# A change to a kernel

A Trainium2 kernel in raw Bass. Each change is traced through the code before it is run; then its result is given, and at the end why.

## The inputs

From the reference program:

~~~python
kernel_name = 'mk_prb_d2_jaxref_r8_6e8930'
~~~

The reference program's inputs, by name, type and shape:

~~~text
L0_attn_x: float32 [4, 512, 128]
L0_attn_wq: float32 [128, 128]
L0_attn_wk: float32 [128, 128]
L0_attn_wv: float32 [128, 128]
L0_attn_wa: float32 [128, 256]
L0_attn_wg: float32 [128, 128]
L0_attn_wo: float32 [128, 128]
L0_attn_rms_scale: float32 [128]
L0_ffn_wqkv: float32 [24, 128]
L0_ffn_w1: float32 [8, 704, 128]
L0_ffn_w2: float32 [8, 128, 352]
L1_attn_A_log: float32 [128, 16]
L1_attn_B_mat: float32 [128, 16]
L1_attn_C_mat: float32 [128, 16]
L1_attn_D_vec: float32 [128]
L1_attn_W_dt: float32 [128, 128]
L1_attn_b_dt: float32 [128]
L1_ffn_router_w: float32 [128, 64]
L1_ffn_router_b: float32 [64]
L1_ffn_w1: float32 [64, 128, 32]
L1_ffn_b1: float32 [64, 32]
L1_ffn_w2: float32 [64, 32, 128]
L1_ffn_b2: float32 [64, 128]
L1_ffn_sw1: float32 [2, 128, 256]
L1_ffn_sb1: float32 [2, 256]
L1_ffn_sw2: float32 [2, 256, 128]
L1_ffn_sb2: float32 [2, 128]
~~~

## The kernel

This version passes the check below. Parts that the changes do not touch are left out, as marked.

~~~python
import math
from contextlib import ExitStack
import concourse.bass as bass
from concourse import mybir
ALU = mybir.AluOpType
ACT = mybir.ActivationFunctionType
AX = mybir.AxisListType.X
F32 = mybir.dt.float32
F32R = mybir.dt.float32r
BF16 = mybir.dt.bfloat16
P = 128
TB = 512
ROUND_TURN = 1.5 * 2.0 ** 10
ROUND_INT = 1.5 * 2.0 ** 23
V_RMS, V_D, V_BDT, V_SB2, V_SB1, V_B1 = 0, 1, 2, 3, 5, 9
N_VEC = 25
class Chain:
    def __init__(self, eng, sem, at=0):
        self.eng, self.sem, self.base, self.n = eng, sem, at, 0
    def __call__(self, ins):
        ins.then_inc(self.sem, 1)
        self.n += 1
        self.wait()
    def wait(self):
        self.eng.wait_ge(self.sem, self.base + self.n)
def program(nc, x, wq, wk, wv, wa, wg, wo, rms_scale, wqkv, w1, w2, A_log, B_mat, C_mat, D_vec, W_dt, b_dt,
            router_w, router_b, rw1, rb1, rw2, rb2, sw1, sb1, sw2, sb2, out):
    NB, T, D = x.shape
    NTOK = NB * T
    NT = NTOK // P
    TPB = TB // P
    E0, F2, _ = w1.shape
    F = F2 // 2
    FT = [(s, min(P, F - s)) for s in range(0, F, P)]
    NF = len(FT)
# ... lines 36 to 39 left out
    ES, _, HS = sw1.shape
# ... lines 41 to 47 left out
    with ExitStack() as ctx:
        def sb(name, shape, dt=F32):
            return ctx.enter_context(nc.sbuf_tensor(name, shape, dt))
        def sem(name):
            return ctx.enter_context(nc.semaphore(name))
        ident = sb("ident", [P, P])
        sel = sb("sel", [P, NG * P], BF16)
        earlier = sb("earlier", [P, E0, E0])
        ones = sb("ones", [P, TB])
        half_pi = sb("half_pi", [P, 1])
# ... lines 58 to 95 left out
        score0 = sb("score0", [P, NT, E0])
        e_raw1 = [sb(f"e_raw1_{j}", [P, 2 * NF, P]) for j in range(2)]
        e_raw2 = [sb(f"e_raw2_{j}", [P, F]) for j in range(2)]
# ... lines 99 to 109 stand in the diff
        win_t = sb("win_t", [P, NTOK])
        cwt = sb("cwt", [P, TB])
        cw_b2 = sb("cw_b2", [E1, 2, TB])
        cw_hm = sb("cw_hm", [P, NTOK], BF16)
        cw_l = sb("cw_l", [P, NTOK], BF16)
        cw_mid = sb("cw_mid", [P, TB], BF16)
        g_raw1 = [sb(f"g_raw1_{j}", [P, GE, H1]) for j in range(2)]
# ... lines 117 to 123 stand in the diff
        g_in = [sem(f"g_in{j}") for j in range(2)]
        g_w2_in = [sem(f"g_w2_in{j}") for j in range(2)]
        dve_own, act_own, pool_own = sem("dve_own"), sem("act_own"), sem("pool_own")
        out_done = sem("out_done")
        consts_ready = sem("consts_ready")
        var_ready, root_ready = sem("var_ready"), sem("root_ready")
        tok_ready = sem("tok_ready")
        small_turned, small_copied = sem("small_turned"), sem("small_copied")
        weights_split = sem("weights_split")
# ... lines 133 to 139 stand in the diff
        u_ready = sem("u_ready")
        dt_made, sp_exp, sp_poly, win_ready = sem("dt_made"), sem("sp_exp"), sem("sp_poly"), sem("win_ready")
        logits_made, r1_arg, r1_exp = sem("logits_made"), sem("r1_arg"), sem("r1_exp")
        cw_ready, cw_turned, cw_copied, cw_split = sem("cw_ready"), sem("cw_turned"), sem("cw_copied"), sem("cw_split")
        sh_made, sh_silu, sh_used, b2_used = sem("sh_made"), sem("sh_silu"), sem("sh_used"), sem("b2_used")
        g_split, h_made, cwx_made = sem("g_split"), sem("h_made"), sem("cwx_made")
        tanh_done, c1_done, hid_done, g_out = sem("tanh_done"), sem("c1_done"), sem("hid_done"), sem("g_out")
        decay_ready, scanned, weighted, y_added = sem("decay_ready"), sem("scanned"), sem("weighted"), sem("y_added")
        y_done, sum_ready, sum_turned, x2_ready = (
            sem("y_done"), sem("sum_ready"), sem("sum_turned"), sem("x2_ready"))
# ... lines 150 to 153 left out
        def blk(buf, b):
            return buf[:, b * TB:(b + 1) * TB]
        act_passed, pool_passed = sem("act_passed"), sem("pool_passed")
        NBLK = NB
# ... lines 158 to 175 stand in the diff
            def load_expert(e, j):
                for half in range(2):
                    r0 = half * F
                    sp.dma_start(e_raw1[j][:, half * NF:half * NF + 2, :],
                                 w1[e, r0:r0 + 2 * P, :].rearrange("... (c p) d -> ... p c d", p=P)
                                 ).then_inc(e_in[j], 16)
                    sp.dma_start(e_raw1[j][0:FT[2][1], half * NF + 2, :],
                                 w1[e, r0 + 2 * P:r0 + F, :]).then_inc(e_in[j], 16)
                sp.dma_start(e_raw2[j][:, :], w2[e, :, :]).then_inc(e_in[j], 16)
# ... lines 185 to 193 left out
            for b in range(NB):
                sp.dma_start(res[:, b * TPB:(b + 1) * TPB, :], x_v[:, b * TPB:(b + 1) * TPB, :]).then_inc(x_in[b], 16)
                if b == 0:
                    sp.dma_start(turn_raw[0:3 * E0, 0, :], wqkv).then_inc(turn_in, 16)
                    sp.dma_start(turn_raw[:, 1, :], W_dt).then_inc(turn_in, 16)
                    sp.dma_start(vec_raw[V_RMS:V_RMS + 1, :], row(rms_scale)).then_inc(turn_in, 16)
                    sp.dma_start(vec_raw[V_D:V_D + 1, :], row(D_vec)).then_inc(turn_in, 16)
                    sp.dma_start(vec_raw[V_BDT:V_BDT + 1, :], row(b_dt)).then_inc(turn_in, 16)
                    sp.dma_start(vec_raw[V_SB2:V_SB2 + ES, :], sb2).then_inc(turn_in, 16)
# ... lines 203 to 207 left out
            for n, w in enumerate((wk, wv, None, None, wg, wq)):
                if w is not None:
                    sp.dma_start(proj_raw[:, n, :], w).then_inc(proj_in, 16)
            sp.dma_start(proj_raw[:, 2:4, :], wa.rearrange("d (c h) -> d c h", h=P)).then_inc(proj_in, 16)
            sp.dma_start(wo_sb[:, :], wo).then_inc(proj_in, 16)
            load_expert(1, 1)
            sp.dma_start(rout_raw[:, :], router_w).then_inc(late_in, 16)
            sp.dma_start(rbias[:, :], row(router_b).to_broadcast([P, E1])).then_inc(late_in, 16)
            sp.dma_start(sw1_raw[:, :, :], sw1.rearrange("e d h -> d e h")).then_inc(late_in, 16)
            sp.dma_start(sw2_sb[:, :, :], sw2.rearrange("e (c h) d -> h (e c) d", h=P)).then_inc(late_in, 16)
            sp.dma_start(b2_sb[:, :], rb2).then_inc(late_in, 16)
            for n, w in enumerate((A_log, B_mat, C_mat)):
                sp.dma_start(ssm_raw[:, n, :], w).then_inc(late_in, 16)
# ... lines 221 to 232 stand in the diff
                    load_group_w1(i * GPI + GPI + j, j)
                for j in range(GPI):
                    sp.wait_ge(g_out, i * GSTEPS + (j + 1) * NBLK + 2)
                    load_group_w2(i * GPI + GPI + j, j)
            for b in range(NB):
                sp.wait_ge(x2_ready, b + 1)
                sp.dma_start(out_v[:, b * TPB:(b + 1) * TPB, :], res[:, b * TPB:(b + 1) * TPB, :]
                             ).then_inc(out_done, 16)
            sp.wait_ge(out_done, 16 * NB)
        @block.gpsimd
        def _(pool):
            own = Chain(pool, pool_own)
            own(pool.memset(ident[:, :], 0.0))
            own(pool.affine_select(out=ident[:, :], in_=ident[:, :], compare_op=ALU.not_equal, fill=1.0,
                                   base=0, pattern=[[-1, P]], channel_multiplier=1))
            pool.nop().then_inc(consts_ready, 1)
            own(pool.memset(earlier[:, :, :], 0.0))
            own(pool.affine_select(out=earlier[:, :, :], in_=earlier[:, :, :], compare_op=ALU.is_ge, fill=1.0,
# ... lines 251 to 256 stand in the diff
                own(pool.tensor_tensor(lo, src, hi.bitcast(F32), ALU.subtract))
            pool.wait_ge(proj_in, 16 * 6)
            split(proj_raw[:, :, :], proj_hi[:, :, :], proj_lo[:, :, :])
            pool.nop().then_inc(weights_split, 1)
            own(pool.memset(sel[:, :], 0.0))
            sel_v = sel[:, :].rearrange("p (c h) -> p c h", h=H1)
            for first in (0, E1):
# ... lines 264 to 269 stand in the diff
            own(pool.tensor_tensor(ssm_cb[:, :], ssm_raw[:, 1, :], ssm_raw[:, 2, :], ALU.mult))
            pool.nop().then_inc(weights_split, 1)
            def split_group(j):
                split(g_raw1[j][:, :, :].rearrange("p e h -> p (e h)"), g_hi[j][:, :], g_lo[j][:, :])
                pool.nop().then_inc(g_split, 1)
# ... lines 275 to 280 stand in the diff
                own(pool.tensor_scalar(p[:, :], e[:, :], -1.0 / 4, 1.0 / 3, ALU.mult, ALU.add))
                own(pool.tensor_tensor(p[:, :], p[:, :], e[:, :], ALU.mult))
                own(pool.tensor_scalar(p[:, :], p[:, :], 1.0, -1.0 / 2, ALU.mult, ALU.add))
                own(pool.tensor_tensor(p[:, :], p[:, :], e[:, :], ALU.mult))
                own(pool.tensor_scalar(p[:, :], p[:, :], 1.0, 1.0, ALU.mult, ALU.add))
                own(pool.tensor_tensor(p[:, :], p[:, :], e[:, :], ALU.mult))
# ... lines 287 to 293 stand in the diff
                    j, tb = divmod(s, NBLK)
                    pool.wait_ge(weighted, i * GSTEPS + s + 1 + RING)
                    pool.nop().then_inc(pool_passed, 1)
                    own(pool.tensor_tensor(blk(y_t, tb), blk(y_t, tb), term_ring[s % 2][:, :], ALU.add))
                    pool.nop().then_inc(y_added, 1)
                    if s % NBLK == NBLK - 1 and not last:
                        pool.wait_ge(g_in[j], i * 16 + 32)
                        pool.wait_ge(h_made, i * GSTEPS + (j + 1) * NBLK)
                        own_split(own, j)
            def own_split(own, j):
                src = g_raw1[j][:, :, :].rearrange("p e h -> p (e h)")
                pool.nop().then_inc(pool_passed, 1)
                own(pool.tensor_scalar(g_hi[j][:, :], src, 1.0, 0.0, ALU.mult, ALU.add))
                own(pool.tensor_tensor(g_lo[j][:, :], src, g_hi[j][:, :].bitcast(F32), ALU.subtract))
                pool.nop().then_inc(g_split, 1)
            pool.nop().then_inc(y_added, 2)
            with pool.Fori(0, NG // GPI - 1) as i:
                turn(i, False)
            turn(NG // GPI - 1, True)
            pool.nop().then_inc(y_done, 1)
        @block.scalar
        def _(act):
            act.wait_ge(var_ready, 1)
            act.activation(nrm[:, 1, :], nrm[:, 0, :], ACT.Sqrt).then_inc(root_ready, 1)
            act.wait_ge(var_ready, 2)
            act.activation(nrm[:, 4, :], nrm[:, 3, :], ACT.Sqrt).then_inc(root_ready, 1)
# ... lines 320 to 343 stand in the diff
                    act.activation(pair[:, :, :], pair[:, :, :], ACT.Exp).then_inc(r0_exp, 1)
                else:
# ... lines 346 to 410 stand in the diff
            for b in range(NBLK):
                e, l, _ = softplus_bufs[b]
                act.wait_ge(dt_made, b + 1)
                own(act.activation(blk(dt_t, b), ps[4 + b][:, :], ACT.Identity, bias=vec_t[:, V_BDT:V_BDT + 1]))
                own(act.activation(e[:, :], blk(dt_t, b), ACT.Abs))
                own(act.activation(e[:, :], e[:, :], ACT.Exp, scale=-1.0))
                own(act.activation(l[:, :], e[:, :], ACT.Ln, bias=1.0))
                act.nop().then_inc(sp_exp, 1)
            for c in range(NSH * NBLK):
                k, tb = divmod(c, NBLK)
# ... lines 421 to 426 left out
                act.activation(hid[:, c % 2, 2, :], ps[2 + c % 2][:, :], ACT.Silu,
                               bias=vec_t[:, V_SB1 + k:V_SB1 + k + 1]).then_inc(sh_silu, 1)
# ... lines 429 to 436 left out
            def decay(i, s):
                act.wait_ge(scanned, i * GSTEPS + s + 1)
                act.nop().then_inc(act_passed, 1)
                act.activation(decay_ring[s % RING][:, :], blk(dt_t, s % NBLK), ACT.Exp,
                               scale=ssm_a[:, bass.ds(i * GPI + s // NBLK, 1)]).then_inc(decay_ready, 1)
            def group_turn(i, last):
                for s in range(GSTEPS):
# ... lines 444 to 447 left out
                    act.activation(sil[:, s % 2, :], ps[s % 2][:, :], ACT.Tanh, scale=0.5,
                                   bias=b1_half[:, bass.ds(g, 1)]).then_inc(tanh_done, 1)
# ... lines 450 to 456 left out
                    act.activation(term_ring[s % 2][:, :], state_ring[s % RING][:, :], ACT.Copy,
                                   scale=ssm_cb[:, bass.ds(g, 1)]).then_inc(weighted, 1)
# ... lines 459 to 465 left out
        def _(dve):
# ... lines 467 to 493 left out
            for t in range(NT):
                dve.tensor_scalar(xr_tok[:, t, :], res[:, t, :], mv[:, t, 0:1], nrm[:, 5, t:t + 1],
                                  ALU.subtract, ALU.mult).then_inc(tok_ready, 1)
# ... lines 497 to 504 left out
            own(dve.tensor_tensor(sb2_sum[:, :], vec_t[:, V_SB2:V_SB2 + 1], vec_t[:, V_SB2 + 1:V_SB2 + 2], ALU.add))
            dve.nop().then_inc(small_copied, 1)
            for b in range(NBLK):
                dve.wait_ge(hi_ready, b + 1)
                dve.tensor_tensor(blk(xn_lo, b), ps[b][:, :], blk(xn_hi, b).bitcast(F32), ALU.subtract
                                  ).then_inc(lo_ready, 1)
            dve.wait_ge(qkv_made, 1)
            own(dve.tensor_copy(qkv[:, :, :].rearrange("p t c -> p (t c)"), ps[0][:, 0:NT * 3 * E0]))
            dve.nop().then_inc(qkv_copied, 1)
            for b in range(NBLK):
# ... lines 515 to 527 stand in the diff
                return a[:, :, None, :].to_broadcast([P, NT, E0, E0])
            pr = pair[:, :, :].rearrange("p t (e j) -> p t e j", j=E0)
            pr2 = pair2[:, :, :].rearrange("p t (e j) -> p t e j", j=E0)
# ... lines 531 to 534 left out
            own(dve.tensor_tensor(pr, pr, over_e(den), ALU.subtract))
            dve.nop().then_inc(r0_arg, 1)
# ... lines 537 to 544 left out
            dve.wait_ge(consts_ready, 2)
# ... lines 546 to 550 left out
            own(dve.tensor_tensor(ex, lg, rrow[:, 0, :, None].to_broadcast([P, NT, E0]), ALU.subtract))
            dve.nop().then_inc(r0_arg, 1)
            dve.wait_ge(r0_exp, 2)
            own(dve.tensor_tensor(ex, ex, rank, ALU.mult))
            own(dve.tensor_reduce(rrow[:, 1, :], ex, AX, ALU.add))
            own(dve.reciprocal(rrow[:, 2, :], rrow[:, 1, :]))
            own(dve.tensor_tensor(score0[:, :, :], ex, rrow[:, 2, :, None].to_broadcast([P, NT, E0]), ALU.mult))
            dve.nop().then_inc(gated, 2)
            dve.nop().then_inc(o_added, 2)
# ... lines 560 to 624 stand in the diff
                        r = res[:, bass.ds(i * TPB, TPB), :].rearrange("p t d -> p (t d)")
                        att(dve.tensor_tensor(r, r, ps[6][:, :], ALU.add))
                def add_output(o):
                    j, tb = divmod(o, NBLK)
                    dve.wait_ge(o_made, i * OUTS + o + 3)
                    dve.wait_ge(o_added, i * OUTS + o + 1)
                    for n in range(TPB):
                        t = tb * TPB + n
                        ins = dve.scalar_tensor_tensor(
                            res[:, t, :], ps[4 + o % 2][:, n * P:(n + 1) * P],
                            score0[:, t, bass.ds(i * EPI + j, 1)], res[:, t, :], ALU.mult, ALU.add)
                    ins.then_inc(o_added, 1)
                for s in range(STEPS):
                    tb, ft = divmod(s % (NBLK * NF), NF)
                    M = FT[ft][1]
                    dve.wait_ge(g_made, i * STEPS + s + 1)
                    dve.wait_ge(silu_done, i * STEPS + s + 3)
                    dve.wait_ge(o_made, i * OUTS + s // NF + 1)
                    dve.tensor_tensor(hid[0:M, tb % 2, ft, :], sil[0:M, s % 2, :], ps[2 + s % 2][0:M, :],
                                      ALU.mult).then_inc(gated, 1)
# ... lines 645 to 654 stand in the diff
            own.wait()
            norm_stats(1)
            dve.wait_ge(root_ready, 3)
            own(dve.reciprocal(nrm[:, 2, :], nrm[:, 1, :]))
            for t in range(NT):
                dve.tensor_scalar(xn_tok[:, t, :], res[:, t, :], mv[:, t, 0:1], nrm[:, 2, t:t + 1],
                                  ALU.subtract, ALU.mult).then_inc(tok_ready, 1)
            for b in range(NBLK):
                dve.wait_ge(u_ready, b + 1)
                own(dve.tensor_copy(blk(xn_hi, b), blk(u_t, b)))
                dve.nop().then_inc(hi_ready, 1)
# ... lines 666 to 750 left out
            for b in range(NBLK):
                dve.wait_ge(sum_turned, b + 1)
                r = res[:, b * TPB:(b + 1) * TPB, :].rearrange("p t d -> p (t d)")
                dve.tensor_tensor(r, r, ps[b][:, :], ALU.add).then_inc(x2_ready, 1)
        @block.tensor
        def _(pe):
            pe.wait_ge(consts_ready, 1)
# ... lines 758 to 760 left out
            pe.transpose(ps[7][:, 2 * P:3 * P], turn_raw[:, 1, :], ident[:, :]).then_inc(small_turned, 1)
            def turn_tiles(src, bank, first):
                for t in range(NT):
                    pe.wait_ge(tok_ready, first + t + 1)
                    ins = pe.transpose(ps[bank + t // TPB][:, (t % TPB) * P:(t % TPB + 1) * P], src[:, t, :], ident[:, :])
                    if t % TPB == TPB - 1:
                        ins.then_inc(turned, 1)
# ... lines 768 to 772 left out
            for t in range(NT):
                ins = product(pe, ps[0][:, t * 3 * E0:(t + 1) * 3 * E0],
# ... lines 775 to 806 stand in the diff
                pe.wait_ge(gated, i * STEPS + s + 1)
                product(pe, ps[2 + s % 2][0:m, :], e_hi[j][:, F + f0:F + f0 + m], e_lo[j][:, F + f0:F + f0 + m],
# ... lines 809 to 814 stand in the diff
                    for ft, (f0, m) in enumerate(FT):
                        ins = pe.matmul(ps[4 + o % 2][:, n * P:(n + 1) * P],
# ... lines 817 to 823 stand in the diff
                def act_step(n):
# ... lines 825 to 867 stand in the diff
                    ins.then_inc(att_pe, 1)
            pe.wait_ge(weights_split, 1)
            pe.wait_ge(qkv_copied, 1)
            pe.nop().then_inc(o_made, 2)
            AHEAD = 2
            for s in range(AHEAD):
# ... lines 874 to 880 stand in the diff
                        hidden(i + 1, s + AHEAD - STEPS)
                    if s % NF == NF - 1:
                        output(i, s // NF)
            with pe.Fori(0, NB - 1) as i:
                turn(i, False)
            turn(NB - 1, True)
# ... lines 887 to 894 left out
            for t in range(NT):
                ins = product(pe, ps[t // 8][:, (t % 8) * E1:(t % 8 + 1) * E1],
                              xn_hi[:, t * P:(t + 1) * P], xn_lo[:, t * P:(t + 1) * P], rout_hi[:, :], rout_lo[:, :])
                if t % 8 == 7:
                    ins.then_inc(logits_made, 1)
            def shared_in(c):
                k, tb = divmod(c, NBLK)
# ... lines 902 to 906 left out
            def shared_out(c):
                k, tb = divmod(c, NBLK)
# ... lines 909 to 919 left out
            for b in range(NBLK):
# ... lines 921 to 923 left out
                for n in range(TPB):
                    ins = pe.transpose(ps[b % 2][:, n * P:(n + 1) * P], xn_tok[:, b * TPB + n, :], ident[:, :])
# ... lines 926 to 931 left out
            def expert_in(i, s):
                j, tb = divmod(s, NBLK)
# ... lines 934 to 942 left out
            def expert_out(i, s, last):
                j, tb = divmod(s, NBLK)
# ... lines 945 to 962 left out
            for b in range(NBLK):
                pe.wait_ge(sum_ready, b + 1)
                for n in range(TPB):
                    ins = pe.transpose(ps[b][:, n * P:(n + 1) * P], y_t[:, b * TB + n * P:b * TB + (n + 1) * P],
# ... lines 967 to 989 left out
~~~

## The check

Each version is built for the chip and then run in the instruction-level simulator with its race detector on. The run must end, and the outputs must be finite and agree with the reference within bounds. A version can fail by a data race, a semaphore race, a deadlock, NaN or inf, wrong values, a read of memory that it has not written, or a refusal by the build. The simulator fills memory that was never written with NaN and refuses most reads of bytes that still belong to an earlier tile. The race detector takes semaphore waits and drains, with what follows from them, as order. Queue order serves between TensorE's matmuls and transposes, except in the row-tile case below; on another engine it does not order a compute instruction's write after an earlier compute instruction's read, whatever the distance. It also counts as data races, when nothing orders them, two engines on one PSUM bank and 32-partition quadrant, reads included; two matmuls from different row tiles of one tiling mode into one bank and quadrant; and two Pool instructions in which different Q7 cores both read or both write the same 16 partitions, the cores being counted from each operand's start partition. A wait on an engine's compute instruction covers its earlier compute instructions. Most reads of SBUF or PSUM bytes last written under another tensor's name are refused, padding included.

## Change 1, to the kernel above

~~~diff
--- before.py
+++ after.py
@@ -99,11 +99,12 @@
         e_hi = [sb(f"e_hi_{j}", [P, F2], F32R) for j in range(2)]
         e_lo = [sb(f"e_lo_{j}", [P, F2], F32R) for j in range(2)]
         e_w2 = [sb(f"e_w2_{j}", [P, NF, P]) for j in range(2)]
+        e_t = [sb(f"e_t_{j}", [P, F2]) for j in range(2)]
+        e_w2_t = [sb(f"e_w2_t_{j}", [P, NF, P]) for j in range(2)]
         sil = sb("sil", [P, 2, TB])
         hid = sb("hid", [P, 2, NF, TB])
         at = {n: sb(f"at_{n}", [P, TB]) for n in (
-            "k", "kv", "ar", "ai", "sq", "m2", "mag", "decay", "theta", "neg", "coarse", "fine",
-            "cos", "sin", "zr", "zi")}
+            "k", "kv", "ar", "ai", "sq", "m2", "mag", "decay", "theta", "neg", "q", "s0", "s1")}
         u_t = xr_tok[:].rearrange("p a b -> p (a b)")
         y_t = xn_tok[:].rearrange("p a b -> p (a b)")
         dt_t = sb("dt_t", [P, NTOK])
@@ -117,7 +118,8 @@
         g_hi = [sb(f"g_hi_{j}", [P, P], F32R) for j in range(2)]
         g_lo = [sb(f"g_lo_{j}", [P, P], F32R) for j in range(2)]
         g_w2 = [sb(f"g_w2_{j}", [P, P]) for j in range(2)]
-        ps = [ctx.enter_context(nc.psum_tensor(f"ps{i}", [P, TB], F32)) for i in range(8)]
+        psum = ctx.enter_context(nc.psum_tensor("psum", [P, 8, TB], F32))
+        ps = [psum[:, n, :] for n in range(8)]
         x_in = [sem(f"x_in{b}") for b in range(NB)]
         turn_in, proj_in, late_in = sem("turn_in"), sem("proj_in"), sem("late_in")
         e_in = [sem(f"e_in{j}") for j in range(2)]
@@ -133,7 +135,7 @@
         turned, hi_ready, lo_ready = sem("turned"), sem("hi_ready"), sem("lo_ready")
         qkv_made, qkv_copied = sem("qkv_made"), sem("qkv_copied")
         r0_arg, r0_exp = sem("r0_arg"), sem("r0_exp")
-        e_turned, e_hi_ready, e_lo_ready = sem("e_turned"), sem("e_hi_ready"), sem("e_lo_ready")
+        e_turned, e_copied, e_split, w2_ready = sem("e_turned"), sem("e_copied"), sem("e_split"), sem("w2_ready")
         a_made, g_made, silu_done, gated = sem("a_made"), sem("g_made"), sem("silu_done"), sem("gated")
         o_made, o_added = sem("o_made"), sem("o_added")
         att_pe, att_act, att_dve = sem("att_pe"), sem("att_act"), sem("att_dve")
@@ -158,18 +160,18 @@
         EPI = 2
         STEPS = EPI * NBLK * NF
         OUTS = EPI * NBLK
-        N_ATT_PE, N_ATT_ACT, N_ATT_DVE = 7, 14, 29
-        PREP_HI, PREP_LO = 4, 2
+        N_ATT_PE, N_ATT_ACT, N_ATT_DVE = 7, 15, 29
         GPI = 2
         GSTEPS = GPI * NBLK
         hid_ring = [hid[:, r, 0, :] for r in range(2)]
         c1_ring = [hid[:, r, 1, :] for r in range(2)]
         RING = 4
         decay_ring = [at[n] for n in ("k", "kv", "m2", "mag")]
-        state_ring = [at[n] for n in ("ar", "ai", "zr", "zi")]
-        term_ring = [at[n] for n in ("sq", "coarse")]
+        state_ring = [at[n] for n in ("ar", "ai", "decay", "theta")]
+        term_ring = [at[n] for n in ("sq", "neg")]
         softplus_bufs = [[at[n] for n in names] for names in (
-            ("cos", "zr", "sin"), ("m2", "decay", "mag"), ("k", "kv", "ar"), ("ai", "coarse", "fine"))]
+            ("s0", "s1", "q"), ("m2", "decay", "mag"), ("k", "kv", "ar"), ("ai", "neg", "sq"))]
+        A = {n: a[:, :] for n, a in at.items()}
         block = ctx.enter_context(nc.Block())
         @block.sync
         def _(sp):
@@ -221,12 +223,9 @@
             load_group(0, 0)
             load_group(1, 1)
             with sp.Fori(0, NB - 1) as i:
-                sp.wait_ge(e_turned, i * 6 + 3)
-                load_expert(i * 2 + 2, 0)
-                sp.wait_ge(e_turned, i * 6 + 6)
-                load_expert(i * 2 + 3, 1)
-            sp.wait_ge(e_turned, (NB - 1) * 6 + 3)
-            load_expert(0, 0)
+                for j in range(EPI):
+                    sp.wait_ge(e_turned, i * 2 * EPI + 2 * j + 2)
+                    load_expert(i * EPI + EPI + j, j)
             with sp.Fori(0, NG // GPI - 1) as i:
                 for j in range(GPI):
                     sp.wait_ge(g_split, i * GPI + j + 1)
@@ -251,6 +250,8 @@
                                    base=0, pattern=[[-1, E0], [1, E0]], channel_multiplier=0))
             own(pool.memset(ones[:, :], 1.0))
             own(pool.memset(half_pi[:, :], math.pi / 2))
+            for j in range(EPI):
+                own(pool.memset(e_w2_t[j][:, :, :], 0.0))
             pool.nop().then_inc(consts_ready, 1)
             def split(src, hi, lo):
                 own(pool.tensor_scalar(hi, src, 1.0, 0.0, ALU.mult, ALU.add))
@@ -264,6 +265,16 @@
                 own(pool.affine_select(out=sel_v, in_=sel_v, compare_op=ALU.not_equal, fill=1.0,
                                        base=-first, pattern=[[-1, E1], [0, H1]], channel_multiplier=1))
             own(pool.memset(cw_l[:, :], 0.0))
+            def expert_w1(j):
+                split(e_t[j][:, :], e_hi[j][:, :], e_lo[j][:, :])
+                pool.nop().then_inc(e_split, 1)
+            def expert_w2(j):
+                own(pool.tensor_scalar(e_w2[j][:, :, :], e_w2_t[j][:, :, :], 1.0, 0.0, ALU.mult, ALU.add))
+                pool.nop().then_inc(w2_ready, 1)
+            for j in range(EPI):
+                pool.wait_ge(e_copied, 2 * j + 2)
+                expert_w1(j)
+                expert_w2(j)
             pool.wait_ge(late_in, 16 * 8)
             split(rout_raw[:, :], rout_hi[:, :], rout_lo[:, :])
             split(sw1_raw[:, :, :], sw1_hi[:, :, :], sw1_lo[:, :, :])
@@ -275,6 +286,19 @@
             for j in range(GPI):
                 pool.wait_ge(g_in[j], 16)
                 split_group(j)
+            n0 = own.n
+            with pool.Fori(0, NB - 1) as i:
+                own = Chain(pool, pool_own, i * 3 * EPI + n0)
+                for j in range(EPI):
+                    pool.wait_ge(e_copied, i * 2 * EPI + 2 * EPI + 2 * j + 1)
+                    pool.wait_ge(g_made, i * STEPS + (j + 1) * NBLK * NF)
+                    pool.nop().then_inc(pool_passed, 1)
+                    expert_w1(j)
+                    pool.wait_ge(e_copied, i * 2 * EPI + 2 * EPI + 2 * j + 2)
+                    pool.wait_ge(o_made, i * OUTS + (j + 1) * NBLK + 2)
+                    pool.nop().then_inc(pool_passed, 1)
+                    expert_w2(j)
+            own = Chain(pool, pool_own, n0 + (NB - 1) * 3 * EPI)
             for b in range(NBLK):
                 pool.wait_ge(sp_exp, b + 1)
                 e, _, p = softplus_bufs[b]
@@ -287,7 +311,7 @@
                 pool.nop().then_inc(sp_poly, 1)
             pool.wait_ge(cw_turned, NBLK)
             own(pool.tensor_scalar(y_t, u_t, vec_t[:, V_D:V_D + 1], 0.0, ALU.mult, ALU.add))
-            n0 = own.n
+            n0 = own.base + own.n
             def turn(i, last):
                 own = Chain(pool, pool_own, i * (GSTEPS + 2 * GPI) + n0)
                 for s in range(GSTEPS):
@@ -320,24 +344,25 @@
             for b in range(NBLK):
                 act.wait_ge(turned, b + 1)
                 act.activation(blk(xn_hi, b), ps[b][:, :], ACT.Copy).then_inc(hi_ready, 1)
-            def prep_w1(j, base):
-                n = base * 3
-                act.wait_ge(e_turned, n + 1)
-                act.activation(e_hi[j][:, 0:F], ps[6][:, 0:F], ACT.Copy).then_inc(e_hi_ready, 1)
-                act.wait_ge(e_turned, n + 2)
-                act.activation(e_hi[j][:, F:F2], ps[7][:, 0:F], ACT.Copy).then_inc(e_hi_ready, 1)
-            def prep_w2(j, base):
-                act.wait_ge(e_turned, base * 3 + 3)
-                act.activation(e_w2[j][:, 0:2, :], ps[6][:, 0:2 * P].rearrange("p (c d) -> p c d", d=P),
-                               ACT.Copy).then_inc(e_hi_ready, 1)
-                act.activation(e_w2[j][0:FT[2][1], 2, :], ps[6][0:FT[2][1], 2 * P:3 * P],
-                               ACT.Copy).then_inc(e_hi_ready, 1)
+            def copy_w1(j, before):
+                act.wait_ge(e_turned, before + 1)
+                own(act.activation(e_t[j][:, :].rearrange("p (n f) -> p n f", f=F), psum[:, 6:8, 0:F], ACT.Copy))
+                act.nop().then_inc(e_copied, 1)
+            def copy_w2(j, before, bank):
+                act.wait_ge(e_turned, before + 2)
+                own(act.activation(e_w2_t[j][:, 0:2, :], ps[bank][:, 0:2 * P].rearrange("p (c d) -> p c d", d=P),
+                                   ACT.Copy))
+                own(act.activation(e_w2_t[j][0:FT[2][1], 2, :], ps[bank][0:FT[2][1], 2 * P:3 * P], ACT.Copy))
+                act.nop().then_inc(e_copied, 1)
             for b in range(NBLK):
                 act.wait_ge(turned, NBLK + b + 1)
                 act.activation(blk(xr_hi, b), ps[4 + b][:, :], ACT.Identity,
                                scale=vec_t[:, V_RMS:V_RMS + 1]).then_inc(hi_ready, 1)
-            prep_w1(0, 0)
-            prep_w2(0, 0)
+            own = Chain(act, act_own)
+            act.wait_ge(consts_ready, 2)
+            for j in range(EPI):
+                copy_w1(j, 2 * j)
+                copy_w2(j, 2 * j, 6 + j)
             for n in range(2):
                 act.wait_ge(r0_arg, n + 1)
                 if n == 0:
@@ -346,65 +371,78 @@
                     act.activation(rsm[:, 1, :, :], rsm[:, 1, :, :], ACT.Exp).then_inc(r0_exp, 1)
             act.nop().then_inc(silu_done, 2)
             act.nop().then_inc(att_act, 1)
-            act.wait_ge(consts_ready, 2)
-            with act.Fori(0, NB) as i:
-                own = Chain(act, att_act, i * N_ATT_ACT + 1)
+            n0 = own.n
+            def turn(i, last):
+                nonlocal own
+                att = Chain(act, att_act, i * N_ATT_ACT + 1)
+                own = Chain(act, act_own, i * 3 * EPI + n0)
                 def pe_step(n):
                     act.wait_ge(att_pe, i * N_ATT_PE + n)
                 def dve_step(n):
                     act.wait_ge(att_dve, i * N_ATT_DVE + 1 + n)
+                def attention(s):
+                    if s == 2:
+                        pe_step(2)
+                        att(act.activation(A["k"], ps[6][:, :], ACT.Copy))
+                    if s == 5:
+                        pe_step(3)
+                        att(act.activation(A["ar"], ps[6][:, :], ACT.Copy))
+                        att(act.activation(A["sq"], A["ar"], ACT.Square))
+                    if s == 6:
+                        pe_step(4)
+                        att(act.activation(A["ai"], ps[7][:, :], ACT.Copy))
+                        att(act.activation(A["m2"], A["ai"], ACT.Square))
+                        att(act.activation(A["neg"], A["ar"], ACT.Abs))
+                    if s == 8:
+                        pe_step(5)
+                        dve_step(3)
+                        att(act.activation(A["sq"], ps[6][:, :], ACT.Silu))
+                        att(act.activation(A["mag"], A["m2"], ACT.Sqrt))
+                    if s == 9:
+                        pe_step(6)
+                        att(act.activation(A["q"], ps[7][:, :], ACT.Copy))
+                    if s == 11:
+                        dve_step(6)
+                        att(act.activation(A["decay"], A["mag"], ACT.Sigmoid))
+                        att(act.activation(A["theta"], A["k"], ACT.Arctan))
+                    if s == 16:
+                        dve_step(18)
+                        att(act.activation(A["m2"], A["theta"], ACT.Abs))
+                        att(act.activation(A["mag"], A["theta"], ACT.Sin, scale=math.pi))
+                        att(act.activation(A["k"], A["m2"], ACT.Sin, scale=-math.pi, bias=half_pi[:, 0:1]))
+                        att(act.activation(A["theta"], A["mag"], ACT.Square))
                 for s in range(STEPS):
-                    if s == 6:
-                        act.wait_ge(o_made, i * OUTS + 2)
-                        prep_w1(1, i * 2 + 1)
-                    if s == 8:
-                        prep_w2(1, i * 2 + 1)
-                    if s == 14:
-                        act.wait_ge(o_made, i * OUTS + NBLK + 2)
-                        prep_w1(0, i * 2 + 2)
-                    if s == 16:
-                        prep_w2(0, i * 2 + 2)
-                    if s == 0:
-                        pe_step(1)
-                        own(act.activation(at["k"][:, :], ps[6][:, :], ACT.Copy))
-                    if s == 2:
-                        pe_step(3)
-                        own(act.activation(at["ar"][:, :], ps[6][:, :], ACT.Copy))
-                    if s == 3:
-                        pe_step(4)
-                        own(act.activation(at["ai"][:, :], ps[7][:, :], ACT.Copy))
-                        own(act.activation(at["sq"][:, :], at["ar"][:, :], ACT.Square))
-                        own(act.activation(at["m2"][:, :], at["ai"][:, :], ACT.Square))
-                        own(act.activation(at["neg"][:, :], at["ar"][:, :], ACT.Abs))
-                    if s == 6:
-                        dve_step(3)
-                        own(act.activation(at["mag"][:, :], at["m2"][:, :], ACT.Sqrt))
-                    if s == 8:
-                        own(act.activation(at["decay"][:, :], at["mag"][:, :], ACT.Sigmoid))
-                        dve_step(6)
-                        own(act.activation(at["theta"][:, :], at["k"][:, :], ACT.Arctan))
-                    if s == 14:
-                        dve_step(17)
-                        own(act.activation(at["m2"][:, :], at["theta"][:, :], ACT.Abs))
-                        own(act.activation(at["mag"][:, :], at["theta"][:, :], ACT.Sin, scale=math.pi))
-                        own(act.activation(at["k"][:, :], at["m2"][:, :], ACT.Sin, scale=-math.pi,
-                                           bias=half_pi[:, 0:1]))
-                        own(act.activation(at["sq"][:, :], at["mag"][:, :], ACT.Square))
-                    if s == 18:
-                        pe_step(5)
-                        own(act.activation(at["m2"][:, :], ps[6][:, :], ACT.Silu))
                     M = FT[s % NF][1]
                     act.wait_ge(a_made, i * STEPS + s + 1)
                     act.wait_ge(gated, i * STEPS + s + 1)
                     act.activation(sil[0:M, s % 2, :], ps[s % 2][0:M, :], ACT.Silu).then_inc(silu_done, 1)
-                assert own.n == N_ATT_ACT
+                    attention(s)
+                    if last:
+                        continue
+                    copied = (i + 1) * 2 * EPI
+                    if s == 12:
+                        act.wait_ge(e_split, i * EPI + 1)
+                        copy_w1(0, copied)
+                    if s == 15:
+                        act.wait_ge(w2_ready, i * EPI + 1)
+                        copy_w2(0, copied, 6)
+                    if s == 18:
+                        act.wait_ge(e_split, i * EPI + 2)
+                        copy_w1(1, copied + 2)
+                    if s == 21:
+                        act.wait_ge(w2_ready, i * EPI + 2)
+                        copy_w2(1, copied + 2, 7)
+                assert att.n == N_ATT_ACT
+            with act.Fori(0, NB - 1) as i:
+                turn(i, False)
+            turn(NB - 1, True)
+            own = Chain(act, act_own, n0 + (NB - 1) * 3 * EPI)
             act.wait_ge(late_in, 16 * 8)
             act.wait_ge(var_ready, 3)
             act.activation(nrm[:, 1, :], nrm[:, 0, :], ACT.Sqrt).then_inc(root_ready, 1)
             for b in range(NBLK):
                 act.wait_ge(turned, 2 * NBLK + b + 1)
                 act.activation(blk(u_t, b), ps[b][:, :], ACT.Copy).then_inc(u_ready, 1)
-            own = Chain(act, act_own)
             own(act.activation(ssm_a[:, :], ssm_raw[:, 0, :], ACT.Exp))
             own(act.activation(ssm_a[:, :], ssm_a[:, :], ACT.Copy, scale=-1.0))
             own(act.activation(b1_half[:, :], vec_t[:, V_B1:V_B1 + NG], ACT.Copy, scale=0.5))
@@ -515,13 +553,6 @@
                 dve.wait_ge(hi_ready, NBLK + b + 1)
                 dve.scalar_tensor_tensor(blk(xr_lo, b), ps[4 + b][:, :], vec_t[:, V_RMS:V_RMS + 1],
                                          blk(xr_hi, b).bitcast(F32), ALU.mult, ALU.subtract).then_inc(lo_ready, 1)
-            def prep(base, j):
-                for half in range(2):
-                    dve.wait_ge(e_hi_ready, base * PREP_HI + half + 1)
-                    dve.tensor_tensor(e_lo[j][:, half * F:(half + 1) * F], ps[6 + half][:, 0:F],
-                                      e_hi[j][:, half * F:(half + 1) * F].bitcast(F32), ALU.subtract
-                                      ).then_inc(e_lo_ready, 1)
-            prep(0, 0)
             def over_e(a):
                 return a[:, :, :, None].to_broadcast([P, NT, E0, E0])
             def over_j(a):
@@ -560,65 +591,59 @@
             dve.nop().then_inc(att_dve, 1)
             with dve.Fori(0, NB) as i:
                 att = Chain(dve, att_dve, i * N_ATT_DVE + 1)
-                A = {n: a[:, :] for n, a in at.items()}
                 def pe_step(n):
                     dve.wait_ge(att_pe, i * N_ATT_PE + n)
                 def act_step(n):
                     dve.wait_ge(att_act, i * N_ATT_ACT + 1 + n)
                 def attention(s):
-                    if s == 1:
-                        pe_step(2)
+                    if s == 2:
+                        pe_step(1)
                         act_step(1)
                         att(dve.tensor_tensor(A["kv"], ps[7][:, :], A["k"], ALU.mult))
-                    if s == 4:
+                    if s == 6:
                         act_step(5)
                         att(dve.tensor_tensor(A["m2"], A["m2"], A["sq"], ALU.add))
                         att(dve.tensor_scalar(A["m2"], A["m2"], 2.0 ** -110, 2.0 ** 117, ALU.max, ALU.min))
-                    if s == 6:
-                        act_step(7)
+                    if s == 9:
+                        act_step(9)
                         att(dve.tensor_tensor(A["k"], A["neg"], A["mag"], ALU.add))
                         att(dve.reciprocal(A["m2"], A["k"]))
-                    if s == 7:
                         att(dve.tensor_tensor(A["k"], A["ai"], A["m2"], ALU.mult))
+                    if s == 10:
                         att(dve.tensor_scalar(A["neg"], A["ar"], 0.0, -2.0, ALU.is_lt, ALU.mult))
-                    if s == 8:
-                        act_step(9)
-                        att(dve.scalar_tensor_tensor(A["theta"], A["neg"], 1.0, A["theta"], ALU.add, ALU.mult))
-                    if s == 9:
-                        att(dve.scalar_tensor_tensor(A["theta"], A["neg"], -math.pi / 4, A["theta"],
-                                                     ALU.mult, ALU.add))
-                        att(dve.tensor_scalar(A["theta"], A["theta"], 1.0 / math.pi, None, ALU.mult))
-                    if s == 10:
-                        att(dve.tensor_scalar(A["coarse"], A["theta"], ROUND_TURN, ROUND_TURN, ALU.add, ALU.subtract))
-                        att(dve.tensor_tensor(A["fine"], A["theta"], A["coarse"], ALU.subtract))
+                        att(dve.tensor_scalar(A["m2"], A["neg"], 1.0, 1.0 / math.pi, ALU.add, ALU.mult))
                     if s == 11:
-                        att(dve.tensor_tensor_scan(A["zr"], ones[:, :], A["coarse"], 0.0, ALU.mult, ALU.add))
+                        act_step(8)
+                        att(dve.tensor_tensor(A["q"], A["q"], A["sq"], ALU.mult))
                     if s == 12:
-                        att(dve.tensor_tensor_scan(A["zi"], ones[:, :], A["fine"], 0.0, ALU.mult, ALU.add))
-                        att(dve.tensor_scalar(A["coarse"], A["zr"], ROUND_INT, ROUND_INT, ALU.add, ALU.subtract))
+                        act_step(11)
+                        att(dve.tensor_tensor(A["theta"], A["theta"], A["m2"], ALU.mult))
+                        att(dve.scalar_tensor_tensor(A["theta"], A["neg"], -0.25, A["theta"], ALU.mult, ALU.add))
+                        att(dve.tensor_scalar(A["ar"], A["theta"], ROUND_TURN, ROUND_TURN, ALU.add, ALU.subtract))
                     if s == 13:
-                        att(dve.tensor_tensor(A["zr"], A["zr"], A["coarse"], ALU.subtract))
-                        att(dve.tensor_tensor(A["theta"], A["zr"], A["zi"], ALU.add))
-                    if s == 15:
-                        act_step(13)
-                        att(dve.scalar_tensor_tensor(A["sin"], A["mag"], 2.0, A["k"], ALU.mult, ALU.mult))
-                        att(dve.tensor_scalar(A["cos"], A["sq"], -2.0, 1.0, ALU.mult, ALU.add))
+                        att(dve.tensor_tensor(A["ai"], A["theta"], A["ar"], ALU.subtract))
+                        att(dve.tensor_tensor_scan(A["k"], ones[:, :], A["ar"], 0.0, ALU.mult, ALU.add))
+                        att(dve.tensor_tensor_scan(A["theta"], ones[:, :], A["ai"], 0.0, ALU.mult, ALU.add))
+                    if s == 14:
+                        att(dve.tensor_scalar(A["ar"], A["k"], ROUND_INT, ROUND_INT, ALU.add, ALU.subtract))
+                        att(dve.tensor_tensor(A["k"], A["k"], A["ar"], ALU.subtract))
+                        att(dve.tensor_tensor(A["theta"], A["k"], A["theta"], ALU.add))
                     if s == 16:
-                        att(dve.tensor_tensor(A["zr"], A["kv"], A["cos"], ALU.mult))
-                        att(dve.tensor_tensor(A["zi"], A["kv"], A["sin"], ALU.mult))
+                        act_step(15)
+                        att(dve.scalar_tensor_tensor(A["neg"], A["mag"], 2.0, A["k"], ALU.mult, ALU.mult))
+                        att(dve.tensor_scalar(A["m2"], A["theta"], -2.0, 1.0, ALU.mult, ALU.add))
                     if s == 17:
-                        att(dve.tensor_tensor_scan(A["coarse"], A["decay"], A["zr"], 0.0, ALU.mult, ALU.add))
-                        att(dve.tensor_tensor_scan(A["fine"], A["decay"], A["zi"], 0.0, ALU.mult, ALU.add))
+                        att(dve.tensor_tensor(A["k"], A["kv"], A["m2"], ALU.mult))
+                        att(dve.tensor_tensor(A["mag"], A["kv"], A["neg"], ALU.mult))
                     if s == 18:
-                        att(dve.tensor_tensor(A["coarse"], A["coarse"], A["cos"], ALU.mult))
-                        att(dve.tensor_tensor(A["fine"], A["fine"], A["sin"], ALU.mult))
+                        att(dve.tensor_tensor_scan(A["ar"], A["decay"], A["k"], 0.0, ALU.mult, ALU.add))
+                        att(dve.tensor_tensor_scan(A["ai"], A["decay"], A["mag"], 0.0, ALU.mult, ALU.add))
                     if s == 19:
-                        att(dve.tensor_tensor(A["coarse"], A["coarse"], A["fine"], ALU.add))
+                        att(dve.tensor_tensor(A["ar"], A["ar"], A["m2"], ALU.mult))
+                        att(dve.tensor_tensor(A["ai"], A["ai"], A["neg"], ALU.mult))
+                        att(dve.tensor_tensor(A["ar"], A["ar"], A["ai"], ALU.add))
                     if s == 20:
-                        pe_step(6)
-                        act_step(14)
-                        att(dve.tensor_tensor(A["coarse"], ps[7][:, :], A["coarse"], ALU.mult))
-                        att(dve.tensor_tensor(A["kv"], A["coarse"], A["m2"], ALU.mult))
+                        att(dve.tensor_tensor(A["kv"], A["ar"], A["q"], ALU.mult))
                     if s == 23:
                         pe_step(7)
                         dve.wait_ge(o_added, i * OUTS + OUTS + 1)
@@ -645,10 +670,6 @@
                     if s % NF == 2 and s >= 5:
                         add_output((s - 5) // NF)
                     attention(s)
-                    if s == 6:
-                        prep(i * 2 + 1, 1)
-                    if s == 14:
-                        prep(i * 2 + 2, 0)
                 add_output(OUTS - 1)
                 assert att.n == N_ATT_DVE
             dve.wait_ge(o_added, NB * OUTS + 2)
@@ -775,32 +796,31 @@
                               xn_hi[:, t * P:(t + 1) * P], xn_lo[:, t * P:(t + 1) * P],
                               turn_hi[:, 0, 0:3 * E0], turn_lo[:, 0, 0:3 * E0])
             ins.then_inc(qkv_made, 1)
-            def turn_expert(j, part, base):
-                if part < 2:
-                    if part == 0:
-                        pe.wait_ge(e_in[j], turn_expert.loads)
+            def turn_w1(j, loads):
+                pe.wait_ge(e_in[j], loads)
+                for half in range(2):
                     for n, (f0, m) in enumerate(FT):
-                        ins = pe.transpose(ps[6 + part][:, f0:f0 + m], e_raw1[j][0:m, part * NF + n, :],
+                        ins = pe.transpose(ps[6 + half][:, f0:f0 + m], e_raw1[j][0:m, half * NF + n, :],
                                            ident[0:m, 0:m])
-                    ins.then_inc(e_turned, 1)
-                else:
-                    pe.wait_ge(e_hi_ready, base * PREP_HI + 1)
-                    pe.wait_ge(e_lo_ready, base * PREP_LO + 1)
-                    for n, (f0, m) in enumerate(FT):
-                        ins = pe.transpose(ps[6][0:m, n * P:(n + 1) * P], e_raw2[j][:, f0:f0 + m], ident[:, :])
-                    ins.then_inc(e_turned, 1)
+                ins.then_inc(e_turned, 1)
+            def turn_w2(j, before, bank):
+                pe.wait_ge(e_copied, before + 1)
+                for n, (f0, m) in enumerate(FT):
+                    ins = pe.transpose(ps[bank][0:m, n * P:(n + 1) * P], e_raw2[j][:, f0:f0 + m], ident[:, :])
+                ins.then_inc(e_turned, 1)
             pe.wait_ge(hi_ready, 2 * NBLK)
             pe.wait_ge(lo_ready, 2 * NBLK)
-            turn_expert.loads = 80
-            for part in range(3):
-                turn_expert(0, part, 0)
+            for j in range(EPI):
+                if j > 0:
+                    pe.wait_ge(e_copied, 2 * j)
+                turn_w1(j, 80)
+                turn_w2(j, 2 * j, 6 + j)
             def hidden(i, s):
                 j, r = divmod(s, NBLK * NF)
                 tb, ft = divmod(r, NF)
                 f0, m = FT[ft]
                 if r == 0:
-                    pe.wait_ge(e_hi_ready, (i * EPI + j) * PREP_HI + PREP_HI)
-                    pe.wait_ge(e_lo_ready, (i * EPI + j) * PREP_LO + PREP_LO)
+                    pe.wait_ge(e_split, i * EPI + j + 1)
                 pe.wait_ge(silu_done, i * STEPS + s + 1)
                 product(pe, ps[s % 2][0:m, :], e_hi[j][:, f0:f0 + m], e_lo[j][:, f0:f0 + m],
                         blk(xn_hi, tb), blk(xn_lo, tb)).then_inc(a_made, 1)
@@ -809,6 +829,8 @@
                         blk(xn_hi, tb), blk(xn_lo, tb)).then_inc(g_made, 1)
             def output(i, o):
                 j, tb = divmod(o, NBLK)
+                if tb == 0:
+                    pe.wait_ge(w2_ready, i * EPI + j + 1)
                 pe.wait_ge(gated, i * STEPS + o * NF + NF + 2)
                 pe.wait_ge(o_added, i * OUTS + o + 1)
                 for n in range(TPB):
@@ -817,7 +839,7 @@
                                         hid[0:m, tb % 2, ft, n * P:(n + 1) * P], e_w2[j][0:m, ft, :],
                                         start=(ft == 0), stop=(ft == NF - 1))
                 ins.then_inc(o_made, 1)
-            def attention(i, s):
+            def attention(i, s, last):
                 def project(n, bank):
                     product(pe, ps[bank][:, :], proj_hi[:, n, :], proj_lo[:, n, :],
                             xr_hi[:, bass.ds(i * TB, TB)], xr_lo[:, bass.ds(i * TB, TB)]).then_inc(att_pe, 1)
@@ -825,43 +847,42 @@
                     pe.wait_ge(att_act, i * N_ATT_ACT + 1 + n)
                 def dve_step(n):
                     pe.wait_ge(att_dve, i * N_ATT_DVE + 1 + n)
+                copied = (i + 1) * 2 * EPI
                 if s == 0:
+                    act_step(0)
+                    pe.wait_ge(e_copied, copied)
+                    project(1, 7)
+                if s == 1:
                     dve_step(0)
-                    pe.wait_ge(e_hi_ready, i * 2 * PREP_HI + PREP_HI)
-                    pe.wait_ge(e_lo_ready, i * 2 * PREP_LO + PREP_LO)
                     project(0, 6)
-                if s == 1:
-                    project(1, 7)
-                if s == 2:
+                if s == 3:
                     act_step(1)
                     project(2, 6)
-                if s == 3:
+                if s == 4:
                     dve_step(1)
                     project(3, 7)
-                if s == 5:
-                    act_step(3)
-                    turn_expert.loads = i * 80 + 80
-                    turn_expert(1, 0, i * 2 + 1)
-                    turn_expert(1, 1, i * 2 + 1)
+                if s == 6:
+                    act_step(2)
+                    project(4, 6)
                 if s == 7:
-                    turn_expert(1, 2, i * 2 + 1)
-                if s == 13:
-                    pe.wait_ge(e_hi_ready, i * 2 * PREP_HI + 2 * PREP_HI)
-                    pe.wait_ge(e_lo_ready, i * 2 * PREP_LO + 2 * PREP_LO)
-                    turn_expert.loads = i * 80 + 160
-                    turn_expert(0, 0, i * 2 + 2)
-                    turn_expert(0, 1, i * 2 + 2)
-                if s == 15:
-                    turn_expert(0, 2, i * 2 + 2)
-                if s == 18:
-                    pe.wait_ge(e_hi_ready, i * 2 * PREP_HI + 3 * PREP_HI)
-                    pe.wait_ge(e_lo_ready, i * 2 * PREP_LO + 3 * PREP_LO)
-                    project(4, 6)
-                if s == 19:
+                    act_step(4)
                     project(5, 7)
+                if not last:
+                    if s == 10:
+                        act_step(8)
+                        turn_w1(0, i * 80 + 160)
+                    if s == 13:
+                        turn_w2(0, copied, 6)
+                    if s == 16:
+                        pe.wait_ge(e_copied, copied + 2)
+                        turn_w1(1, i * 80 + 160)
+                    if s == 19:
+                        turn_w2(1, copied + 2, 7)
                 if s == 22:
-                    act_step(14)
+                    act_step(8)
                     dve_step(28)
+                    if not last:
+                        pe.wait_ge(e_copied, copied + 3)
                     for n in range(TPB):
                         ins = pe.matmul(ps[6][:, n * P:(n + 1) * P], at["kv"][:, n * P:(n + 1) * P], wo_sb[:, :],
                                         start=True, stop=True)
@@ -874,7 +895,7 @@
                 hidden(0, s)
             def turn(i, last):
                 for s in range(STEPS):
-                    attention(i, s)
+                    attention(i, s, last)
                     if s + AHEAD < STEPS:
                         hidden(i, s + AHEAD)
                     elif not last:
~~~

### Trace

1. Hunks in order.
- Buffers: adds `e_t`, `e_w2_t`; `at` drops from 16 names to 13, with `q`, `s0`, `s1` new.
- PSUM: one tensor `psum` [P, 8, TB], with `ps[n]` as its slices.
- Semaphores: `e_copied`, `e_split`, `w2_ready` replace `e_hi_ready`, `e_lo_ready`.
- Constants: `N_ATT_ACT` 14 to 15; rings and softplus buffers renamed.
- SP: reloads of both experts wait on `e_turned`, two counts per expert.
- Pool: memset of `e_w2_t`; `expert_w1`/`expert_w2` at the start and in a new Fori; `n0` uses the base.
- ACT: `copy_w1`, `copy_w2`; the attention steps move; Fori plus a peeled last turn.
- DVE: `prep` removed; attention re-ordered on fewer buffers.
- PE: `turn_w1` (banks 6 and 7), `turn_w2` (bank 6 or 7); projections move; `output` waits `w2_ready`.

2. Sizes. `softplus_bufs` has four entries, one per block, so NBLK = NB = 4. The code names `FT[2]` as the last tile, so NF = 3. Thus STEPS = 24, OUTS = 8, EPI = 2.

3. Counts per trip.
- ACT: `k` 1; `ar` 2, `sq` 3; `ai` 4, `m2` 5, `neg` 6; at s = 8 Silu into `sq` 7, `mag` 8; at s = 9 `q` 9; `decay` 10, `theta` 11; four at s = 16 reach 15. This equals `N_ATT_ACT`.
- DVE: ends of steps are 1 (s=2), 3 (6), 6 (9), 8 (10), 9 (11), 12, 15, 18 (14), 20 (16), 22, 24, 27 (19), 28 (20), 29 (23). This equals 29.
- PE: V 1, K 2, the two `wa` halves 3 and 4, gate 5, Q 6, output 7. This equals 7.

4. Start-up. PE runs `turn_w1(0)` (`e_turned` 1), waits `e_copied` 1, `turn_w2` into bank 6 (2), waits `e_copied` 2, `turn_w1(1)` (3), waits 3, `turn_w2` into bank 7 (4). ACT waits 1, 2, 3, 4 in the same order. Before this, `pe.wait_ge(lo_ready, 2 * NBLK)` covers the readers of banks 6 and 7 from the `xr` split. Pool waits `e_copied` 2 and 4. The chain advances without a cycle. The unwritten rows of `e_w2_t` come from the Pool memset, which ACT awaits through `consts_ready` 2.

5. Banks 6 and 7 in trip 0, early steps. PE s = 0 writes V to 7, s = 1 writes K to 6. ACT s = 2 waits `att_pe` 2, reads 6; DVE waits `pe_step(1)` and `act_step(1)`, reads 7. PE s = 3 waits `act_step(1)` before bank 6; s = 4 waits `dve_step(1)` before bank 7. At s = 6 `act_step(2)` covers the `ar` copy of bank 6, and at s = 7 `act_step(4)` covers the `ai` copy of bank 7. These close.

6. PE s = 10: `act_step(8)` then `turn_w1(0, i * 80 + 160)`, which transposes into `ps[6 + half]`, so into both 6 and 7. Who read them last? Bank 6: Silu into `sq`, count 7, covered. Bank 7: `att(act.activation(A["q"], ps[7][:, :], ACT.Copy))` at s = 9, count 9. The wait of 8 is satisfied by the `mag` Sqrt, the instruction before it. Question: does another wait cover count 9?

7. Other waits on PE before that point, trip 0. At s = 9 `hidden(0, 11)` waits `silu_done` 12. ACT seeds it with 2, so 12 means ten Silus, steps 0 to 9. ACT issues Silu 9 first and only then calls `attention(9)`, so the `q` copy is after it. The second half of `hidden(0, 11)` waits `gated` 12, which with the seed 2 is DVE's step 9 product; DVE does that before its own `attention(9)`, where `act_step(9)` stands. So nothing flows through DVE either. `output` at s = 8 waits `gated` 11 and `o_added` 3, both earlier. `e_in` is a DMA count whose SP issue waits on `e_turned` 2 only. No edge runs from the `q` copy to the transposes.

8. The other direction: the `q` copy waits only `pe_step(6)`, the Q projection. It does not wait on the transposes. The ACT read and TensorE write of bank 7, all quadrants, are unordered. The Trainium skill's PSUM page says two engines on one bank and quadrant at once collide, and that a semaphore must guard it by bank. Even if timing usually puts the copy first, order here would need count 9. This happens on trips 0 to NB − 2.

9. Does DVE have the same trouble with `q`? At s = 11 it waits `act_step(8)` and reads `A["q"]`, but at s = 9 the same engine already waited `act_step(9)`. That read is ordered.

10. Remaining places: PE s = 13 waits `e_copied` 5 (ACT s = 12), s = 16 waits 6 (ACT s = 15), s = 19 waits 7 (ACT s = 18). Each ACT step needs `a_made` issued at least two PE steps before, so no cycle. The output matmul at s = 22 waits 7, which covers the copy out of bank 6. The next trip starts with `e_copied` 8 before bank 7 and `dve_step(0)` before bank 6. The last trip needs 16, and 4 + 3·4 = 16 exist.

11. Pool Fori, i = 0: `e_copied` 5 and `g_made` 12 before `e_hi[0]` is rewritten; `o_made` 6 means outputs 0 to 3 with the seed 2, the last readers of `e_w2[0]`. `hidden(1, 0)` waits `e_split` 3. ACT's rewrite of `e_t[0]` waits `e_split` 1, that of `e_w2_t[0]` `w2_ready` 1. Chains of 6 per trip match on both engines. These close.

12. Operands: `psum[:, 6:8, 0:F]` is one ACT read over two banks, stepping along the partition, with its partitions in dim 0; PE outputs stay within one bank. Pool touches only SBUF. Space: three [P, 512] fp32 buffers go (6 KiB), while two [P, F2] and two [P, 384] come, at most 9 KiB in all for F = 384. The total cannot be formed.

13. Weighing: deadlock, counts and reused SBUF close. The wait at PE s = 10 falls one count short of the bank 7 read, and no other wait repairs it. The forecast is a data race on PSUM bank 7, between ACT's copy into `q` and the second half of `turn_w1(0)`, present on every schedule as missing order.

Verdict before the run: it fails with a data race (chance of passing: 4 in 100).

### Result

The version failed with a data race.

~~~text
PsumBankConflict: PSUM bank conflict (core 0): PE WRITE(psum) and the earlier Activation READ(psum) both use PSUM bank 7, partitions 0-31, and nothing orders them: the earlier instruction is Activation instruction #37 and engine PE is only synchronized with Activation instructions through #36.
Prior Instruction I-748 : ACT Activation wait:S[att_pe]>=R[Activation_tmp_745] out=[dt.float32@at_q_set:[[512, 128], [1, 512]]] in=[dt.float32@psum_set+3584:[[4096, 128], [1, 512]], 0, 1, 0] func=ActivationFunctionType.Copy  update:S[att_act]++1
Current Instruction I-2996 :  PE Matmult out=[dt.float32@psum_set+3584:[[4096, 128], [1, 128]]] in=[dt.float32@ident_set:[[128, 128], [1, 128]], dt.float32@e_raw1_0_set+384:[[768, 128], [1, 128]]] start_tensor_calc=True stop_tensor_calc=True is_transpose=True tile_size=(128, 128) tile_position=(0, 0) 
~~~

## Trying a fix

Steps 6 to 8 found this fault. Activation instruction #37, I-748, is the bank 7 copy into `A["q"]`, count 9 of `att_act`; PE is synchronized only through #36, the Sqrt of count 8. I-2996 is a bank 7 transpose of `turn_w1(0, i * 80 + 160)`, so its wait needs count 9.

~~~diff
--- before.py
+++ after.py
@@ -870,5 +870,5 @@
                 if not last:
                     if s == 10:
-                        act_step(8)
+                        act_step(9)
                         turn_w1(0, i * 80 + 160)
                     if s == 13:
~~~

Count 9 follows the copy out of bank 7 and, by the chain, the Silu out of bank 6. No cycle arises: the copy needs `att_pe` 6 and `a_made` 10, both issued at PE s = 7. At s = 22 the wait of 8 still serves, as only bank 6 is written. A second fault hidden by the first, in the Pool loop or in left-out lines, is the remaining risk. Chance of passing: 85 in 100.

The patched version passed the check.

The run confirms that count 9 before `turn_w1(0, i * 80 + 160)` cures the fault, and the check found no second fault behind it; the patched version was not run on a chip. The first try reads "only through #36, the Sqrt of count 8": ACT issues Silu 9 between that Sqrt and the copy, so #36 is likely Silu 9. Only the overlap of these transposes with the copy is given up.

## Why change 1 failed

The rule that decides the case comes from the check and the PSUM page: two engines on one bank and quadrant need an order, so this write must be ordered, by its own wait or by what follows from earlier ones, after the last reader of every bank it writes.

Before the change, Q was projected into bank 7 only at s = 19, after both experts' transposes, and DVE read it there; `dve_step(0)` covered that read at the next trip. The first transposes, at s = 5, waited `act_step(3)`, then the count of the `ai` copy out of bank 7.

A chip could be harmed: the page reports PSUM_COLLISION with wrong reads, and the transposes could also overwrite Q before it is copied. How often the timing hits is not run.

The trace in hindsight. The trace holds, except that step 6 calls the `mag` Sqrt the instruction before the copy: it is the step before it in `att_act`, and ACT issues Silu 9 between them, as step 7 says. Steps 6 and 7 decided it. Recounts agree: 15 ACT, 29 DVE and 7 PE increments per trip, `e_copied` 4 + 3·4 = 16.

Step 9's order of `q` on DVE holds in the failing version and in the patched version.

Step 2's NB = 4 is inferred from four `softplus_bufs` entries, and step 12 forms no space total; neither bears on the fault.

To carry over. When work is moved onto shared PSUM banks, see that waits, direct or through other engines, order each access after the other engines' earlier accesses to every bank and quadrant it touches; `turn_w1` writes two banks, and the wait covered the last reader of bank 6 only.
